# A change to a kernel

A Trainium2 kernel in Tile for eight cores. Each change is traced through the code before it is run; then its result is given, and at the end why.

## The inputs

From the reference program:

~~~python
kernel_name = 'mk_adaln_d1_jaxref_r8_e65401'
~~~

The reference program's inputs, by name, type and shape, before any split over the cores:

~~~text
L0_attn_x: bfloat16 [2, 1024, 256]
L0_attn_slope_rate: bfloat16 [16, 1, 1]
L0_attn_W_qkvu: bfloat16 [1024, 256]
L0_attn_W_out: bfloat16 [256, 256]
L0_ffn_wg: bfloat16 [8, 256]
L0_ffn_sh_gate: bfloat16 [512, 256]
L0_ffn_sh_up: bfloat16 [512, 256]
L0_ffn_sh_down: bfloat16 [256, 512]
L0_ffn_ex_gate: bfloat16 [8, 512, 256]
L0_ffn_ex_up: bfloat16 [8, 512, 256]
L0_ffn_ex_down: bfloat16 [8, 256, 512]
L0_c: bfloat16 [2, 256]
L0_wmod: bfloat16 [256, 1536]
~~~

## The kernel

This version passes the check below. Parts that the changes do not touch are left out, as marked.

~~~python
import concourse.bass as bass
from concourse import mybir
BF = mybir.dt.bfloat16
F32 = mybir.dt.float32
AL = mybir.AluOpType
AF = mybir.ActivationFunctionType
AX = mybir.AxisListType
RG = [list(range(8))]
ET = mybir.EngineType
C = 96
ALL = ("core_a", "core_b", "hbm")
def input_shard_spec():
    return {
        "L0_attn_x": ("core_a", ("core_b", "hbm"), None),
        "L0_c": ("core_a", None),
        "L0_ffn_sh_gate": (ALL, None),
        "L0_ffn_sh_up": (ALL, None),
        "L0_ffn_sh_down": (ALL, None),
        "L0_ffn_ex_gate": (ALL, None, None),
        "L0_ffn_ex_up": (ALL, None, None),
        "L0_ffn_ex_down": (ALL, None, None),
    }
def kernel(tc, ins, outs):
    nc = tc.nc
    V, S, G, T = nc.vector, nc.scalar, nc.gpsimd, nc.tensor
    out = outs[0][:].rearrange("b n d -> (b n) d").rearrange("(r t p) d -> p r t d", r=8, t=2)
    with tc.sbuf_pool(name="sb", bufs=1) as sb, tc.sbuf_pool(name="wk", bufs=3) as wk, tc.psum_pool(
        name="ps", bufs=7
    ) as ps, tc.psum_pool(name="pf", bufs=1) as pf, tc.manual_schedule(engines={ET.PE, ET.Activation, ET.DVE, ET.Pool}):
        def tl(shape, dt, name):
            return sb.tile(shape, dt, name=name)
        def bank(dt=F32):
            return ps.tile([128, 512 if dt == F32 else 1024], dt, name="bank", tag="bank")
# ... lines 34 to 41 left out
        eg = tl([128, 4, 256], BF, "eg")
# ... lines 43 to 48 left out
        D = nc.sync.dma_start
        D(out=x[:], in_=ins["L0_attn_x"][0].rearrange("(t p) d -> p t d", p=128))
        S.dma_start(out=sB[:], in_=ins["L0_attn_slope_rate"][:].rearrange("h a b -> (a b) h").to_broadcast([128, 16]))
        S.dma_start(out=cT[:], in_=ins["L0_c"][0].rearrange("(k p) -> p k", p=128))
# ... lines 53 to 67 left out
        G.memset(one16[:], 1.0)
        ones = tl([128, 128], F32, "ones")
        G.memset(ones[:], 1.0)
        idb = tl([128, 128], BF, "idb")
        G.affine_select(out=idb[:], in_=ones[:], pattern=[[1, 128]], compare_op=AL.is_equal, fill=0.0, base=0, channel_multiplier=-1)
        jm = tl([128, 2], F32, "jm")
        G.iota(jm[:], pattern=[[128, 2]], base=-255, channel_multiplier=1, allow_small_or_imprecise_dtypes=True)
# ... lines 75 to 78 left out
        G.affine_select(out=bd0[:], in_=ones[:, 0:8], pattern=[[-16, 8]], compare_op=AL.is_ge, fill=0.0, base=0, channel_multiplier=1)
        G.affine_select(out=bd[:], in_=bd0[:], pattern=[[16, 8]], compare_op=AL.is_ge, fill=0.0, base=15, channel_multiplier=-1)
# ... lines 81 to 83 left out
        G.affine_select(out=tim[:], in_=ti[:], pattern=[[1, 128]], compare_op=AL.is_ge, fill=1e30, base=0, channel_multiplier=-1)
        ip1 = tl([128, 128], F32, "ip1")
        G.iota(ip1[:], pattern=[[1, 128]], base=1, channel_multiplier=0, allow_small_or_imprecise_dtypes=True)
        lnh = tl([128, 1], F32, "lnh")
        G.memset(lnh[:], -0.6931471805599453)
        def warm(n):
            p = bank()
            for _ in range(n):
                T.matmul(p[:], lhsT=one16[:, 0:128], rhs=one16[:], start=True, stop=True)
        warm(8)
        def ln_stats(src, i, mv):
            st = wk.tile([128, 6], F32, name="st")
            V.bn_stats(out=st[:], in_=src)
            V.bn_aggr(out=mv[:, i, :], in_=st[:])
# ... lines 98 to 102 left out
        V.tensor_scalar(out=ve1[:], in0=mv1[:, :, 1], scalar1=1e-5, scalar2=None, op0=AL.add)
        targ = tl([128, 16, 128], F32, "targ")
        DT = tl([128, 16, 128], BF, "DT")
        def dta(lo, hi):
            n = hi - lo
            G.tensor_tensor(out=targ[:, lo:hi], in0=tim[:].unsqueeze(1).to_broadcast([128, n, 128]), in1=sB[:, lo:hi].unsqueeze(2).to_broadcast([128, n, 128]), op=AL.mult)
        def dtx(lo, hi):
            S.activation(out=DT[:, lo:hi, :], in_=targ[:, lo:hi], func=AF.Exp, scale=-1.0)
        dta(0, 4)
# ... lines 112 to 115 left out
        nsP = tl([128, 2], F32, "nsP")
# ... lines 117 to 122 left out
        S.activation(out=th0[:], in_=cT[:], func=AF.Tanh, scale=0.5)
        V.tensor_scalar(out=th0[:], in0=th0[:], scalar1=0.5, scalar2=0.5, op0=AL.mult, op1=AL.add)
        V.tensor_tensor(out=sel[:], in0=sB[:].rearrange("p (a h) -> p a h", a=2), in1=bd[:].unsqueeze(1).to_broadcast([128, 2, 8]), op=AL.mult)
        V.tensor_tensor(out=sc[:], in0=th0[:], in1=cT[:], op=AL.mult)
        V.tensor_reduce(out=nsP[:], in_=sel[:], axis=AX.X, op=AL.add, negate=True)
        V.tensor_copy(out=sch[:], in_=sc[:])
        V.tensor_reduce(out=par[:], in_=bd[:].rearrange("p (h two) -> p two h", two=2), axis=AX.X, op=AL.add)
        V.tensor_tensor(out=scl[:], in0=sc[:], in1=sch[:], op=AL.subtract)
        V.tensor_scalar(out=par[:], in0=par[:], scalar1=0.25, scalar2=None, op0=AL.mult)
        G.tensor_tensor(out=rs1[:], in0=ve1[:], in1=mhalf[:], op=AL.pow)
# ... lines 133 to 135 left out
        S.activation(out=e128[:], in_=nsP[:], func=AF.Exp, scale=128.0)
# ... lines 137 to 142 left out
        G.affine_select(out=dm1[:], in_=dm0[:], pattern=[[1, 8], [-1, 8]], compare_op=AL.is_ge, fill=1e30, base=-1, channel_multiplier=0)
# ... lines 144 to 147 left out
        dta(12, 16)
        om256 = tl([128, 128], F32, "om256")
        G.memset(om256[:], 1.0 / 256)
        tri = tl([128, 128], BF, "tri")
        G.affine_select(out=tri[:], in_=ones[:], pattern=[[1, 128]], compare_op=AL.is_gt, fill=0.0, base=0, channel_multiplier=-1)
        wqT = tl([128, 2, 1024], BF, "wqT")
        SC = lambda out, in_: S.copy(out, in_)
        VC = V.tensor_copy
        def wtrans(lo, hi, ev_=VC):
            n = (hi - lo) * 128
            p = bank(BF)
            for k in range(2):
                for t in range(lo, hi):
                    T.transpose(p[:, k * n + (t - lo) * 128 : k * n + (t - lo) * 128 + 128], wq[:, t, k * 128 : k * 128 + 128], idb[:])
            ev_(out=wqT[:, :, lo * 128 : hi * 128], in_=p[:, 0 : 2 * n].rearrange("p (k c) -> p k c", k=2))
        mod = tl([128, 4, 2], F32, "mod")
        def modcols(mp, i, m, both):
            for j in range(2):
                n = 0
                for k in range(2):
                    for c_ in ((sch, scl) if both else (sch,)):
                        T.matmul(mp[:, i * 2 + j : i * 2 + j + 1], lhsT=wm[:, k, m * 256 + j * 128 : m * 256 + j * 128 + 128], rhs=c_[:, k : k + 1], start=n == 0, stop=k == 1 and (c_ is scl or not both))
                        n += 1
        def tr4(src, p):
            for b in range(2):
                for k in range(2):
                    T.transpose(p[:, k * 256 + b * 128 : k * 256 + b * 128 + 128], src[:, b, k * 128 : k * 128 + 128], idb[:])
        wtrans(2, 6, SC)
        dtx(4, 8)
        mp = bank()
        modcols(mp, 0, 0, False)
        modcols(mp, 1, 1, False)
        V.tensor_copy(out=mod[:, 0, :], in_=mp[:, 0:2])
        V.tensor_scalar(out=mod[:, 1, :], in0=mp[:, 2:4], scalar1=1.0, scalar2=None, op0=AL.add)
        pxt = bank(BF)
        tr4(xn, pxt)
        hT = tl([128, 2, 256], BF, "hT")
        for k in range(2):
            V.tensor_scalar(out=hT[:, k, :], in0=pxt[:, k * 256 : k * 256 + 256], scalar1=mod[:, 1, k : k + 1], scalar2=mod[:, 0, k : k + 1], op0=AL.mult, op1=AL.add)
        wtrans(0, 2)
        ks = tl([128, 2, 256], BF, "ks")
        thk = tl([128, 2, 256], F32, "thk")
        vn = tl([128, 2, 256], BF, "vn")
        kvp = []
        for b in range(2):
            p = bank()
            kvp.append(p)
            for k in range(2):
                T.matmul(p[:], lhsT=hT[:, k, b * 128 : b * 128 + 128], rhs=wqT[:, k, 256:768], start=k == 0, stop=k == 1)
        qdec = tl([128, 2, 128], BF, "qdec")
        ctab = tl([128, 2, 64], F32, "ctab")
        for hf in range(2):
            S.activation(out=qdec[:, hf, :], in_=ip1[:], func=AF.Exp, scale=nsP[:, hf : hf + 1], bias=lnh[:])
        for b in range(2):
            S.activation(out=thk[:, b, :], in_=kvp[b][:, 0:256], func=AF.Tanh, scale=0.5)
            V.tensor_copy(out=vn[:, b, :], in_=kvp[b][:, 256:512])
        qTp, kTp = bank(), bank()
        for z, p in ((0, qTp), (1, kTp)):
            for hf in range(2):
                for k in range(2):
                    T.matmul(p[:, hf * 256 : hf * 256 + 256], lhsT=wqT[:, k, z * 256 + hf * 128 : z * 256 + hf * 128 + 128], rhs=hT[:, k, :], start=k == 0, stop=k == 1)
        thq = tl([128, 2, 512], F32, "thq")
        for z, p in ((0, qTp), (1, kTp)):
            S.activation(out=thq[:, z, :], in_=p[:], func=AF.Tanh, scale=0.5)
        dtx(8, 12)
        dtx(12, 16)
        for hf in range(2):
            S.activation(out=ctab[:, hf, :], in_=dm[:].rearrange("p a b -> p (a b)"), func=AF.Exp, scale=nsP[:, hf : hf + 1])
        ev = [tl([128, 6, 8, 64], BF, "ev0")] + [tl([128, 8, 1024], BF, f"ev{i}") for i in (1, 2, 3)]
        my = [tl([128, 384], BF, "my0")] + [tl([128, 1024], BF, f"my{i}") for i in (1, 2, 3)]
        kva = tl([128, 8, 32], F32, "kva")
        PH = ((0, 128), (128, 256))
        om = [tl([128, 2, h1 - h0], BF, f"om{h0}") for h0, h1 in PH]
        oa = tl([128, 8, 2, 256], BF, "oa")
        PAT = "R p f -> S p R f"
        with tc.collective(replica_groups=RG, shared_outs=[e[:] for e in ev] + [kva[:]] + [oa[:]], sems=5 + len(PH)) as cc:
            def bcast(i, dst, src, pat=PAT):
                inc = cc.remote_dma_broadcast_einops(dst, src, remote_sem=cc.sems[i], repeat=pat)
                cc.wait_inc(cc.sems[i], inc, acquire=[dst])
            kd = tl([128, 3, 256], BF, "kd")
            hd = "p (h d) -> p h d"
            def kdm(i, b, j):
                V.scalar_tensor_tensor(
                    out=kd[:, i, :].rearrange(hd, h=16), in0=ks[:, b, :].rearrange(hd, h=16), scalar=0.5,
                    in1=kdec[:, j, :].unsqueeze(2).to_broadcast([128, 16, 16]), op0=AL.mult, op1=AL.mult)
            mp = bank()
            for i, m in enumerate((2, 5, 3, 4)):
                modcols(mp, i, m, i < 2)
            gm = tl([128, 8], F32, "gm")
            ga4 = tl([128, 4], F32, "ga4")
            gs4 = tl([128, 4], F32, "gs4")
            gv = tl([128, 4], F32, "gv")
            V.tensor_copy(out=gm[:], in_=mp[:, 0:8])
            V.scalar_tensor_tensor(out=ga4[:], in0=gm[:, 0:4], scalar=-1.0, in1=gm[:, 0:4], op0=AL.mult, op1=AL.max)
            V.tensor_scalar(out=gs4[:], in0=gm[:, 0:4], scalar1=0.0, scalar2=0.5, op0=AL.is_ge, op1=AL.subtract)
            V.tensor_scalar(out=ga4[:], in0=ga4[:], scalar1=0.25, scalar2=2.0, op0=AL.max, op1=AL.mult)
            V.tensor_tensor(out=gv[:], in0=ga4[:], in1=gs4[:], op=AL.mult)
            V.tensor_copy(out=mod[:, 2, :], in_=gm[:, 4:6])
            V.tensor_scalar(out=mod[:, 3, :], in0=gm[:, 6:8], scalar1=1.0, scalar2=None, op0=AL.add)
            for b in range(2):
                V.scalar_tensor_tensor(out=ks[:, b, :], in0=thk[:, b, :], scalar=1.0, in1=kvp[b][:, 0:256], op0=AL.add, op1=AL.mult)
                kdm(b, b, b)
            kdm(2, 0, 1)
            qs = tl([128, 2, 256], BF, "qs")
            kT = tl([128, 2, 256], BF, "kT")
            qe = tl([128, 2, 2, 256], BF, "qe")
            qd = tl([128, 2, 256], BF, "qd")
            fl2 = "p a b -> p (a b)"
            V.scalar_tensor_tensor(out=qs[:].rearrange(fl2), in0=thq[:, 0, :], scalar=1.0, in1=qTp[:], op0=AL.add, op1=AL.mult)
            lp = bank()
            for hf in range(2):
                c = slice(hf * 128, hf * 128 + 128)
                for b in range(2):
                    T.matmul(lp[:, c], lhsT=kd[:, b, c], rhs=vn[:, b, c], start=b == 0, stop=b == 1)
# ... lines 262 to 267 left out
            V.scalar_tensor_tensor(out=kT[:].rearrange(fl2), in0=thq[:, 1, :], scalar=1.0, in1=kTp[:], op0=AL.add, op1=AL.mult)
            for z in range(2):
                V.tensor_scalar(out=qe[:, z], in0=qs[:], scalar1=par[:, z : z + 1], scalar2=None, op0=AL.mult)
            G.tensor_tensor(out=qd[:].rearrange("p f (b i) -> p f b i", b=2), in0=qs[:].rearrange("p f (b i) -> p f b i", b=2),
                            in1=qdec[:].unsqueeze(2).to_broadcast([128, 2, 2, 128]), op=AL.mult)
            p = bank(BF)
            for k in range(2):
                T.transpose(p[:, k * 64 : k * 64 + 64], shg[:, k * 128 : k * 128 + 128], idb[0:64, 0:64])
# ... lines 276 to 279 left out
            bcast(0, ev[0][:], my[0][:].rearrange("p (q f) -> p q f", q=6), "R p q f -> S p q R f")
            def ewt(i, w):
                p = bank(BF)
                if i < 3:
                    for k in range(2):
                        for t in range(4):
                            T.transpose(p[:, k * 512 + t * 128 : k * 512 + t * 128 + 128], w[:, t, k * 128 : k * 128 + 128], idb[:])
                else:
                    for t in range(4):
                        for j in range(2):
                            T.transpose(p[:, t * 256 + j * 128 : t * 256 + j * 128 + 128], w[:, j, t * 128 : t * 128 + 128], idb[:])
                return p
            acc = pf.tile([128, 512], F32, name="acc", tag="acc")
            P = tl([128, 2, 16, 128], BF, "P")
            hv = lambda t: t.rearrange("p (f i w) t -> p i f w t", f=2, i=4)
            v4 = "p (f w t) -> p f w t"
            def smm(b):
                ps4 = [bank() for _ in range(4)]
                for i in range(4):
                    for f in range(2):
                        r0 = 32 * i
                        T.matmul(ps4[i][:, f * 256 : f * 256 + 256], lhsT=kT[r0 : r0 + 32, f, b * 128 : b * 128 + 128], rhs=qe[r0 : r0 + 32, :, f, b * 128 : b * 128 + 128], start=True, stop=True, tile_position=(r0, 0))
                return ps4
            def smask(b, ps4, via):
                for i in range(4):
                    o, d = hv(P[:, b])[:, i], hv(DT[:])[:, i]
                    if via[i] == "D":
                        V.tensor_tensor(out=o, in0=ps4[i][:].rearrange(v4, f=2, w=2), in1=d, op=AL.mult)
                    else:
                        s16 = wk.tile([128, 512], BF, name="s16")
                        S.copy(s16[:], ps4[i][:])
                        (V if via[i] == "A" else G).tensor_tensor(out=o, in0=s16[:].rearrange(v4, f=2, w=2), in1=d, op=AL.mult)
            def intra(b):
                for h in range(16):
                    T.matmul(acc[:, b * 256 + h * 16 : b * 256 + h * 16 + 16], lhsT=P[:, b, h, :], rhs=vn[:, b, h * 16 : h * 16 + 16], start=b == 0 and h == 0, stop=False, skip_group_check=True)
            s0 = smm(0)
            smask(0, s0, "DAAA")
            pw = ewt(1, eg)
            S.copy(my[1][:], pw[:])
            bcast(1, ev[1][:], my[1][:])
            l0 = bank()
            for hf in range(2):
                c = slice(hf * 128, hf * 128 + 128)
                T.matmul(l0[:, c], lhsT=kd[:, 2, c], rhs=vn[:, 0, c], start=True, stop=True)
            L0m = tl([128, 2, 8, 16], F32, "L0m")
            V.tensor_tensor(out=L0m[:], in0=l0[:, 0:256].rearrange("p (a h e) -> p a h e", a=2, h=8), in1=bdb, op=AL.mult)
            s1 = smm(1)
            intra(0)
            pid = V.partition_id()
            coef = tl([128, 2, 8], F32, "coef")
            V.tensor_copy(out=coef[:], in_=ctab[:, :, bass.ds(pid * 8, 8)])
            S0 = tl([128, 2, 16], F32, "S0")
            sm = tl([128, 2, 16, 8], F32, "sm")
            V.tensor_tensor(out=sm[:], in0=kva[:].rearrange("p r (a e) -> p a e r", a=2), in1=coef[:].unsqueeze(2).to_broadcast([128, 2, 16, 8]), op=AL.mult)
            V.tensor_reduce(out=S0[:], in_=sm[:], axis=AX.X, op=AL.add)
            Sd = tl([128, 2, 2, 8, 16], BF, "Sd")
            V.tensor_tensor(out=Sd[:, 0], in0=S0[:].unsqueeze(2).to_broadcast([128, 2, 8, 16]), in1=bdb, op=AL.mult)
            fl = "p h e -> p (h e)"
            smask(1, s1, "ADAA")
            for hf in range(2):
                V.scalar_tensor_tensor(out=Sd[:, 1, hf].rearrange(fl), in0=Sd[:, 0, hf].rearrange(fl), scalar=e128[:, hf : hf + 1], in1=L0m[:, hf].rearrange(fl), op0=AL.mult, op1=AL.add)
            un = tl([128, 2, 256], BF, "un")
            wtrans(6, 8)
            pun = bank()
            for b in range(2):
                for k in range(2):
                    T.matmul(pun[:, b * 256 : b * 256 + 256], lhsT=hT[:, k, b * 128 : b * 128 + 128], rhs=wqT[:, k, 768:1024], start=k == 0, stop=k == 1)
            S.copy(un[:].rearrange(fl2), pun[:])
            pw = ewt(2, eu)
            S.copy(my[2][:], pw[:])
            bcast(2, ev[2][:], my[2][:])
            def inter(b):
                for hf in range(2):
                    T.matmul(acc[:, b * 256 + hf * 128 : b * 256 + hf * 128 + 128], lhsT=qd[:, hf, b * 128 : b * 128 + 128], rhs=Sd[:, b, hf].rearrange(fl), start=False, stop=True, skip_group_check=True)
            inter(0)
            wos = tl([128, 2, 256], BF, "wos")
            woT = tl([128, 2, 256], BF, "woT")
            for t in range(2):
                S.mul(wos[:, t, :], wo[:, t, :], gv[:, t : t + 1])
            gdg = tl([128, 2, 128], F32, "gdg")
            for j in range(2):
                G.tensor_scalar(out=gdg[:, j, :], in0=idb[:], scalar1=gv[:, 2 + j : 3 + j], scalar2=None, op0=AL.mult)
            intra(1)
            inter(1)
            p = bank(BF)
            for k in range(2):
                for t in range(2):
                    T.transpose(p[:, k * 256 + t * 128 : k * 256 + t * 128 + 128], wos[:, t, k * 128 : k * 128 + 128], idb[:])
            S.copy(woT[:].rearrange(fl2), p[:, 0:512])
            S.preload_act_table(AF.Silu)
            x1 = tl([128, 2, 256], F32, "x1")
            x1s = tl([128, 2, 2, 256], BF, "x1s")
            mv2 = tl([128, 2, 2], F32, "mv2")
            ve2 = tl([128, 2], F32, "ve2")
            rs2 = tl([128, 2], F32, "rs2")
# ... lines 375 to 380 left out
            junk = tl([128, 2, 256], F32, "junk")
            aps = []
            for b in range(2):
                V.tensor_tensor(out=uo[:, b, :], in0=acc[:, b * 256 : b * 256 + 256], in1=un[:, b, :], op=AL.mult)
                S.activation(out=junk[:, b, :], in_=acc[:, b * 256 : b * 256 + 256], func=AF.Square, accum_out=ss[:, b : b + 1])
                V.tensor_scalar(out=rq[:, b : b + 1], in0=ss[:, b : b + 1], scalar1=1.0 / 256, scalar2=1e-6, op0=AL.mult, op1=AL.add)
                G.tensor_tensor(out=rr[:, b : b + 1], in0=rq[:, b : b + 1], in1=mhalf[:, 0:1], op=AL.pow)
                pt = bank(BF)
                for k in range(2):
                    T.transpose(pt[:, k * 128 : k * 128 + 128], uo[:, b, k * 128 : k * 128 + 128], idb[:])
                SC(out=uT[:, b, :], in_=pt[:, 0:256])
                ap = bank()
                aps.append(ap)
                for k in range(2):
                    T.matmul(ap[:, 0:256], lhsT=uT[:, b, k * 128 : k * 128 + 128], rhs=woT[:, k, :], start=k == 0, stop=k == 1)
            wgT = tl([128, 2, 8], F32, "wgT")
            wgs = tl([128, 2, 8], F32, "wgs")
            wgc = tl([128, 2, 8], F32, "wgc")
            wgh = tl([128, 2, 2, 8], BF, "wgh")
            sbb = tl([128, 2, 128], F32, "sbb")
            bias = tl([128, 8], F32, "bias")
            gbB = tl([128, 256], F32, "gbB")
            p = bank(BF)
            for k in range(2):
                T.transpose(p[:, k * 8 : k * 8 + 8], wg[:, k * 128 : k * 128 + 128], idb[0:8, 0:8])
            V.tensor_copy(out=wgT[:], in_=p[:, 0:16].rearrange("p (k d) -> p k d", k=2))
            V.tensor_tensor(out=wgs[:], in0=wgT[:], in1=mod[:, 3, :].unsqueeze(2).to_broadcast([128, 2, 8]), op=AL.mult)
            V.tensor_copy(out=sbb[:], in_=mod[:, 2, :].unsqueeze(2).to_broadcast([128, 2, 128]))
            p = bank()
            for k in range(2):
                T.matmul(p[:, 0:8], lhsT=om256[:], rhs=wgs[:, k, :], start=k == 0, stop=k == 1)
            for k in range(2):
                T.matmul(p[:, 8:16], lhsT=sbb[:, k, :], rhs=wgT[:, k, :], start=k == 0, stop=k == 1)
            for b in range(2):
                V.scalar_tensor_tensor(out=x1[:, b, :], in0=aps[b][:, 0:256], scalar=rr[:, b : b + 1], in1=x[:, b, :], op0=AL.mult, op1=AL.add)
                S.copy(x1s[:, 0, b, :], x1[:, b, :])
                ln_stats(x1[:, b, :], b, mv2)
            V.tensor_scalar(out=ve2[:], in0=mv2[:, :, 1], scalar1=1e-5, scalar2=None, op0=AL.add)
            G.tensor_tensor(out=rs2[:], in0=ve2[:], in1=mhalf[:], op=AL.pow)
            V.tensor_tensor(out=wgc[:], in0=wgs[:], in1=p[:, 0:8].unsqueeze(1).to_broadcast([128, 2, 8]), op=AL.subtract)
            V.tensor_copy(out=bias[:], in_=p[:, 8:16])
            V.tensor_copy(out=wgh[:, 0], in_=wgc[:])
            V.tensor_tensor(out=wgh[:, 1], in0=wgc[:], in1=wgh[:, 0], op=AL.subtract)
            for b in range(2):
                V.tensor_tensor(out=x1s[:, 1, b, :], in0=x1[:, b, :], in1=x1s[:, 0, b, :], op=AL.subtract)
            iot = tl([128, C, 8], BF, "iot")
            G.iota(iot[:], pattern=[[1, C], [0, 8]], base=-256, channel_multiplier=0, allow_small_or_imprecise_dtypes=True)
            x1T = tl([128, 2, 2, 256], BF, "x1T")
            for z in range(2):
                p = bank(BF)
                tr4(x1s[:, z], p)
                (SC if z == 0 else VC)(out=x1T[:, z].rearrange(fl2), in_=p[:, 0:512])
            lg = bank()
            for b in range(2):
                for q, (z, w) in enumerate(((0, 0), (0, 1), (1, 0))):
                    for k in range(2):
                        T.matmul(lg[:, b * 8 : b * 8 + 8], lhsT=x1T[:, z, k, b * 128 : b * 128 + 128], rhs=wgh[:, w, k, :], start=q == 0 and k == 0, stop=q == 2 and k == 1)
            xh = tl([128, 2, 256], BF, "xh")
            V.scalar_tensor_tensor(out=nmr[:], in0=mv2[:, :, 0], scalar=-1.0, in1=rs2[:], op0=AL.mult, op1=AL.mult)
            for b in range(2):
                S.activation(out=xh[:, b, :], in_=x1[:, b, :], func=AF.Identity, scale=rs2[:, b : b + 1], bias=nmr[:, b : b + 1])
            lgs = tl([128, 2, 8], F32, "lgs")
            m8 = tl([128, 2, 8], F32, "m8")
# ... lines 444 to 478 left out
            def shared_gu(t2):
                pg, pu = bank(), bank()
                for i, p in ((0, pg), (1, pu)):
                    for t in range(2):
                        T_ = t2 * 2 + t
                        for k in range(2):
                            T.matmul(p[:, t * 256 : t * 256 + 256], lhsT=ev[0][:, i * 2 + k, 2 * T_ : 2 * T_ + 2, :].rearrange("p a b -> p (a b)"), rhs=h2T[:, k, :], start=k == 0, stop=k == 1)
                sg = wk.tile([128, 512], BF, name="sg")
                S.activation(out=sg[:], in_=pg[:], func=AF.Silu)
                return lambda: V.tensor_tensor(out=hs[:, t2 * 2 : t2 * 2 + 2, :].rearrange(fl2), in0=pu[:], in1=sg[:], op=AL.mult)
# ... lines 489 to 493 left out
            CH = C // 2
# ... lines 495 to 506 left out
            def expert_gu(e):
                pg, pu = bank(), bank()
                for i, p in ((0, pg), (1, pu)):
                    for t in range(4):
                        for k in range(2):
                            T.matmul(p[:, t * C : t * C + C], lhsT=ev[1 + i][:, e, k * 512 + t * 128 : k * 512 + t * 128 + 128], rhs=xg[:, k, e, :], start=k == 0, stop=k == 1)
                sg = wk.tile([128, 512], BF, name="sg")
                S.activation(out=sg[:, 0 : 4 * C], in_=pg[:, 0 : 4 * C], func=AF.Silu)
                V.tensor_tensor(out=hh[:, e, :], in0=pu[:, 0 : 4 * C], in1=sg[:, 0 : 4 * C], op=AL.mult)
            ohT = tl([C, 2, 8, 128], BF, "ohT")
            fin = pf.tile([128, 512], F32, name="fin", tag="acc")
            for e in range(3):
                expert_gu(e)
            for b in range(2):
# ... lines 521 to 529 left out
                expert_gu(e)
            for b in range(2):
                for t in range(4):
                    T.matmul(fin[:, b * 256 : b * 256 + 256], lhsT=hs[:, t, b * 128 : b * 128 + 128], rhs=ev[0][:, 4 + t // 2, :, (t % 2) * 32 : (t % 2) * 32 + 32], start=b == 0 and t == 0, stop=False, skip_group_check=True)
            incs = []
            ft = tl([128, 2, 256], F32, "ft")
            for n, (h0, h1) in enumerate(PH):
                w = h1 - h0
                ys = []
                def scatter(e, y):
                    for b in range(2):
                        T.matmul(fin[:, b * 256 + h0 : b * 256 + h1], lhsT=ohT[:, b, e, :], rhs=y, start=False, stop=e == 7 and n == len(PH) - 1, skip_group_check=True)
                for e2 in range(4):
                    p = bank()
                    for e in (2 * e2, 2 * e2 + 1):
                        for t in range(4):
                            T.matmul(p[0:C, (e % 2) * w : (e % 2) * w + w], lhsT=hh[:, e, t * C : t * C + C], rhs=ev[3][:, e, t * 256 + h0 : t * 256 + h1], start=t == 0, stop=t == 3)
                    y = wk.tile([C, 2 * w], BF, name="y", bufs=4)
                    (SC if e2 % 2 == 0 else VC)(out=y[:], in_=p[0:C, 0 : 2 * w])
                    ys.append(y)
                    if e2:
                        for e in (0, 1):
                            scatter(2 * e2 - 2 + e, ys[e2 - 1][:, e * w : e * w + w])
                for e in (0, 1):
                    scatter(6 + e, ys[3][:, e * w : e * w + w])
                fv = fin[:].rearrange("p (b d) -> p b d", b=2)[:, :, h0:h1]
                V.tensor_tensor(out=ft[:, :, h0:h1], in0=fv, in1=gbB[:, h0:h1].unsqueeze(1).to_broadcast([128, 2, w]), op=AL.mult)
                V.tensor_tensor(out=om[n][:], in0=ft[:, :, h0:h1], in1=x1[:, :, h0:h1], op=AL.add)
                incs.append(cc.remote_dma_broadcast_einops(oa[:, :, :, h0:h1], om[n][:], remote_sem=cc.sems[5 + n], repeat="R p t d -> S p R t d"))
            for n, inc in enumerate(incs):
                cc.wait_inc(cc.sems[5 + n], inc, acquire=[oa[:, :, :, PH[n][0] : PH[n][1]]])
            for b in range(2):
                nc.sync.dma_start(out=out[:, :, b, :], in_=oa[:, :, b, :])
~~~

## The check

Each version is built for the chip and then run in the instruction-level simulator with its race detector on. The run must end, and the outputs must be finite and agree with the reference within bounds. A version can fail by a data race, a semaphore race, a deadlock, NaN or inf, wrong values, a read of memory that it has not written, or a refusal by the build. The simulator fills memory that was never written with NaN and refuses most reads of bytes that still belong to an earlier tile. Tile gives a tile its slot at its first write; tiles of one tag take their slots in the order in which the code first writes them, while other ready work may be reordered; a deadlock over slots is found when the kernel is built. The race detector takes semaphore waits and drains, with what follows from them, as order. Queue order serves between TensorE's matmuls and transposes, except in the row-tile case below; on another engine it does not order a compute instruction's write after an earlier compute instruction's read, whatever the distance. It also counts as data races, when nothing orders them, two engines on one PSUM bank and 32-partition quadrant, reads included; two matmuls from different row tiles of one tiling mode into one bank and quadrant; and two Pool instructions in which different Q7 cores both read or both write the same 16 partitions, the cores being counted from each operand's start partition. A wait on an engine's compute instruction covers its earlier compute instructions. Most reads of SBUF or PSUM bytes last written under another tensor's name are refused, padding included.

## Change 1, to the kernel above

~~~diff
--- before.py
+++ after.py
@@ -25,7 +25,7 @@
     V, S, G, T = nc.vector, nc.scalar, nc.gpsimd, nc.tensor
     out = outs[0][:].rearrange("b n d -> (b n) d").rearrange("(r t p) d -> p r t d", r=8, t=2)
     with tc.sbuf_pool(name="sb", bufs=1) as sb, tc.sbuf_pool(name="wk", bufs=3) as wk, tc.psum_pool(
-        name="ps", bufs=7
+        name="ps", bufs=6
     ) as ps, tc.psum_pool(name="pf", bufs=1) as pf, tc.manual_schedule(engines={ET.PE, ET.Activation, ET.DVE, ET.Pool}):
         def tl(shape, dt, name):
             return sb.tile(shape, dt, name=name)
@@ -68,6 +68,7 @@
         G.memset(one16[:], 1.0)
         ones = tl([128, 128], F32, "ones")
         G.memset(ones[:], 1.0)
+        idf = tl([128, 128], F32, "idf")
         idb = tl([128, 128], BF, "idb")
         G.affine_select(out=idb[:], in_=ones[:], pattern=[[1, 128]], compare_op=AL.is_equal, fill=0.0, base=0, channel_multiplier=-1)
         jm = tl([128, 2], F32, "jm")
@@ -148,6 +149,7 @@
         dta(12, 16)
         om256 = tl([128, 128], F32, "om256")
         G.memset(om256[:], 1.0 / 256)
+        G.affine_select(out=idf[:], in_=ones[:], pattern=[[1, 128]], compare_op=AL.is_equal, fill=0.0, base=0, channel_multiplier=-1)
         tri = tl([128, 128], BF, "tri")
         G.affine_select(out=tri[:], in_=ones[:], pattern=[[1, 128]], compare_op=AL.is_gt, fill=0.0, base=0, channel_multiplier=-1)
         wqT = tl([128, 2, 1024], BF, "wqT")
@@ -186,33 +188,32 @@
             V.tensor_scalar(out=hT[:, k, :], in0=pxt[:, k * 256 : k * 256 + 256], scalar1=mod[:, 1, k : k + 1], scalar2=mod[:, 0, k : k + 1], op0=AL.mult, op1=AL.add)
         wtrans(0, 2)
         ks = tl([128, 2, 256], BF, "ks")
-        thk = tl([128, 2, 256], F32, "thk")
+        thk = tl([128, 512], F32, "thk")
         vn = tl([128, 2, 256], BF, "vn")
-        kvp = []
-        for b in range(2):
-            p = bank()
-            kvp.append(p)
-            for k in range(2):
-                T.matmul(p[:], lhsT=hT[:, k, b * 128 : b * 128 + 128], rhs=wqT[:, k, 256:768], start=k == 0, stop=k == 1)
         qdec = tl([128, 2, 128], BF, "qdec")
         ctab = tl([128, 2, 64], F32, "ctab")
-        for hf in range(2):
-            S.activation(out=qdec[:, hf, :], in_=ip1[:], func=AF.Exp, scale=nsP[:, hf : hf + 1], bias=lnh[:])
-        for b in range(2):
-            S.activation(out=thk[:, b, :], in_=kvp[b][:, 0:256], func=AF.Tanh, scale=0.5)
-            V.tensor_copy(out=vn[:, b, :], in_=kvp[b][:, 256:512])
-        qTp, kTp = bank(), bank()
+        thq = tl([128, 2, 512], F32, "thq")
+        fl2 = "p a b -> p (a b)"
+        def natural(p, c):
+            for b in range(2):
+                for k in range(2):
+                    T.matmul(p[:, b * 256 : b * 256 + 256], lhsT=hT[:, k, b * 128 : b * 128 + 128], rhs=wqT[:, k, c * 256 : c * 256 + 256], start=k == 0, stop=k == 1)
+        kp, vp, qTp, kTp = bank(), bank(), bank(), bank()
+        natural(kp, 1)
+        natural(vp, 2)
+        S.activation(out=thk[:], in_=kp[:], func=AF.Tanh, scale=0.5)
+        S.copy(vn[:].rearrange(fl2), vp[:])
         for z, p in ((0, qTp), (1, kTp)):
             for hf in range(2):
                 for k in range(2):
                     T.matmul(p[:, hf * 256 : hf * 256 + 256], lhsT=wqT[:, k, z * 256 + hf * 128 : z * 256 + hf * 128 + 128], rhs=hT[:, k, :], start=k == 0, stop=k == 1)
-        thq = tl([128, 2, 512], F32, "thq")
-        for z, p in ((0, qTp), (1, kTp)):
             S.activation(out=thq[:, z, :], in_=p[:], func=AF.Tanh, scale=0.5)
         dtx(8, 12)
         dtx(12, 16)
         for hf in range(2):
             S.activation(out=ctab[:, hf, :], in_=dm[:].rearrange("p a b -> p (a b)"), func=AF.Exp, scale=nsP[:, hf : hf + 1])
+        for hf in range(2):
+            S.activation(out=qdec[:, hf, :], in_=ip1[:], func=AF.Exp, scale=nsP[:, hf : hf + 1], bias=lnh[:])
         ev = [tl([128, 6, 8, 64], BF, "ev0")] + [tl([128, 8, 1024], BF, f"ev{i}") for i in (1, 2, 3)]
         my = [tl([128, 384], BF, "my0")] + [tl([128, 1024], BF, f"my{i}") for i in (1, 2, 3)]
         kva = tl([128, 8, 32], F32, "kva")
@@ -220,7 +221,7 @@
         om = [tl([128, 2, h1 - h0], BF, f"om{h0}") for h0, h1 in PH]
         oa = tl([128, 8, 2, 256], BF, "oa")
         PAT = "R p f -> S p R f"
-        with tc.collective(replica_groups=RG, shared_outs=[e[:] for e in ev] + [kva[:]] + [oa[:]], sems=5 + len(PH)) as cc:
+        with tc.collective(replica_groups=RG, shared_outs=[e[:] for e in ev] + [kva[:]] + [oa[:]], sems=8) as cc:
             def bcast(i, dst, src, pat=PAT):
                 inc = cc.remote_dma_broadcast_einops(dst, src, remote_sem=cc.sems[i], repeat=pat)
                 cc.wait_inc(cc.sems[i], inc, acquire=[dst])
@@ -230,30 +231,17 @@
                 V.scalar_tensor_tensor(
                     out=kd[:, i, :].rearrange(hd, h=16), in0=ks[:, b, :].rearrange(hd, h=16), scalar=0.5,
                     in1=kdec[:, j, :].unsqueeze(2).to_broadcast([128, 16, 16]), op0=AL.mult, op1=AL.mult)
-            mp = bank()
-            for i, m in enumerate((2, 5, 3, 4)):
-                modcols(mp, i, m, i < 2)
-            gm = tl([128, 8], F32, "gm")
-            ga4 = tl([128, 4], F32, "ga4")
-            gs4 = tl([128, 4], F32, "gs4")
-            gv = tl([128, 4], F32, "gv")
-            V.tensor_copy(out=gm[:], in_=mp[:, 0:8])
-            V.scalar_tensor_tensor(out=ga4[:], in0=gm[:, 0:4], scalar=-1.0, in1=gm[:, 0:4], op0=AL.mult, op1=AL.max)
-            V.tensor_scalar(out=gs4[:], in0=gm[:, 0:4], scalar1=0.0, scalar2=0.5, op0=AL.is_ge, op1=AL.subtract)
-            V.tensor_scalar(out=ga4[:], in0=ga4[:], scalar1=0.25, scalar2=2.0, op0=AL.max, op1=AL.mult)
-            V.tensor_tensor(out=gv[:], in0=ga4[:], in1=gs4[:], op=AL.mult)
-            V.tensor_copy(out=mod[:, 2, :], in_=gm[:, 4:6])
-            V.tensor_scalar(out=mod[:, 3, :], in0=gm[:, 6:8], scalar1=1.0, scalar2=None, op0=AL.add)
-            for b in range(2):
-                V.scalar_tensor_tensor(out=ks[:, b, :], in0=thk[:, b, :], scalar=1.0, in1=kvp[b][:, 0:256], op0=AL.add, op1=AL.mult)
-                kdm(b, b, b)
-            kdm(2, 0, 1)
             qs = tl([128, 2, 256], BF, "qs")
             kT = tl([128, 2, 256], BF, "kT")
             qe = tl([128, 2, 2, 256], BF, "qe")
             qd = tl([128, 2, 256], BF, "qd")
-            fl2 = "p a b -> p (a b)"
+            V.scalar_tensor_tensor(out=ks[:].rearrange(fl2), in0=thk[:], scalar=1.0, in1=kp[:], op0=AL.add, op1=AL.mult)
+            for b in range(2):
+                kdm(b, b, b)
             V.scalar_tensor_tensor(out=qs[:].rearrange(fl2), in0=thq[:, 0, :], scalar=1.0, in1=qTp[:], op0=AL.add, op1=AL.mult)
+            mp = bank()
+            for i, m in enumerate((2, 5, 3, 4)):
+                modcols(mp, i, m, i < 2)
             lp = bank()
             for hf in range(2):
                 c = slice(hf * 128, hf * 128 + 128)
@@ -268,8 +256,7 @@
             V.scalar_tensor_tensor(out=kT[:].rearrange(fl2), in0=thq[:, 1, :], scalar=1.0, in1=kTp[:], op0=AL.add, op1=AL.mult)
             for z in range(2):
                 V.tensor_scalar(out=qe[:, z], in0=qs[:], scalar1=par[:, z : z + 1], scalar2=None, op0=AL.mult)
-            G.tensor_tensor(out=qd[:].rearrange("p f (b i) -> p f b i", b=2), in0=qs[:].rearrange("p f (b i) -> p f b i", b=2),
-                            in1=qdec[:].unsqueeze(2).to_broadcast([128, 2, 2, 128]), op=AL.mult)
+            wtrans(6, 8, SC)
             p = bank(BF)
             for k in range(2):
                 T.transpose(p[:, k * 64 : k * 64 + 64], shg[:, k * 128 : k * 128 + 128], idb[0:64, 0:64])
@@ -289,7 +276,12 @@
                         for j in range(2):
                             T.transpose(p[:, t * 256 + j * 128 : t * 256 + j * 128 + 128], w[:, j, t * 128 : t * 128 + 128], idb[:])
                 return p
-            acc = pf.tile([128, 512], F32, name="acc", tag="acc")
+            pw = ewt(1, eg)
+            V.tensor_copy(out=my[1][:], in_=pw[:])
+            bcast(1, ev[1][:], my[1][:])
+            G.tensor_tensor(out=qd[:].rearrange("p f (b i) -> p f b i", b=2), in0=qs[:].rearrange("p f (b i) -> p f b i", b=2),
+                            in1=qdec[:].unsqueeze(2).to_broadcast([128, 2, 2, 128]), op=AL.mult)
+            acc = [pf.tile([128, 512], F32, name=f"acc{b}", tag=f"acc{b}") for b in range(2)]
             P = tl([128, 2, 16, 128], BF, "P")
             hv = lambda t: t.rearrange("p (f i w) t -> p i f w t", f=2, i=4)
             v4 = "p (f w t) -> p f w t"
@@ -308,23 +300,27 @@
                     else:
                         s16 = wk.tile([128, 512], BF, name="s16")
                         S.copy(s16[:], ps4[i][:])
-                        (V if via[i] == "A" else G).tensor_tensor(out=o, in0=s16[:].rearrange(v4, f=2, w=2), in1=d, op=AL.mult)
+                        V.tensor_tensor(out=o, in0=s16[:].rearrange(v4, f=2, w=2), in1=d, op=AL.mult)
             def intra(b):
                 for h in range(16):
-                    T.matmul(acc[:, b * 256 + h * 16 : b * 256 + h * 16 + 16], lhsT=P[:, b, h, :], rhs=vn[:, b, h * 16 : h * 16 + 16], start=b == 0 and h == 0, stop=False, skip_group_check=True)
+                    T.matmul(acc[b][:, h * 16 : h * 16 + 16], lhsT=P[:, b, h, :], rhs=vn[:, b, h * 16 : h * 16 + 16], start=h == 0, stop=False, skip_group_check=True)
+            def inter(b):
+                for hf in range(2):
+                    T.matmul(acc[b][:, hf * 128 : hf * 128 + 128], lhsT=qd[:, hf, b * 128 : b * 128 + 128], rhs=Sd[:, b, hf].rearrange(fl), start=False, stop=True, skip_group_check=True)
+            un = tl([128, 2, 256], BF, "un")
             s0 = smm(0)
             smask(0, s0, "DAAA")
-            pw = ewt(1, eg)
-            S.copy(my[1][:], pw[:])
-            bcast(1, ev[1][:], my[1][:])
+            pun = bank()
+            natural(pun, 3)
+            S.copy(un[:].rearrange(fl2), pun[:])
+            kdm(2, 0, 1)
             l0 = bank()
             for hf in range(2):
                 c = slice(hf * 128, hf * 128 + 128)
                 T.matmul(l0[:, c], lhsT=kd[:, 2, c], rhs=vn[:, 0, c], start=True, stop=True)
+            intra(0)
+            s1 = smm(1)
             L0m = tl([128, 2, 8, 16], F32, "L0m")
-            V.tensor_tensor(out=L0m[:], in0=l0[:, 0:256].rearrange("p (a h e) -> p a h e", a=2, h=8), in1=bdb, op=AL.mult)
-            s1 = smm(1)
-            intra(0)
             pid = V.partition_id()
             coef = tl([128, 2, 8], F32, "coef")
             V.tensor_copy(out=coef[:], in_=ctab[:, :, bass.ds(pid * 8, 8)])
@@ -332,43 +328,47 @@
             sm = tl([128, 2, 16, 8], F32, "sm")
             V.tensor_tensor(out=sm[:], in0=kva[:].rearrange("p r (a e) -> p a e r", a=2), in1=coef[:].unsqueeze(2).to_broadcast([128, 2, 16, 8]), op=AL.mult)
             V.tensor_reduce(out=S0[:], in_=sm[:], axis=AX.X, op=AL.add)
+            V.tensor_tensor(out=L0m[:], in0=l0[:, 0:256].rearrange("p (a h e) -> p a h e", a=2, h=8), in1=bdb, op=AL.mult)
             Sd = tl([128, 2, 2, 8, 16], BF, "Sd")
+            fl = "p h e -> p (h e)"
             V.tensor_tensor(out=Sd[:, 0], in0=S0[:].unsqueeze(2).to_broadcast([128, 2, 8, 16]), in1=bdb, op=AL.mult)
-            fl = "p h e -> p (h e)"
-            smask(1, s1, "ADAA")
+            inter(0)
+            smask(1, s1, "AADA")
             for hf in range(2):
                 V.scalar_tensor_tensor(out=Sd[:, 1, hf].rearrange(fl), in0=Sd[:, 0, hf].rearrange(fl), scalar=e128[:, hf : hf + 1], in1=L0m[:, hf].rearrange(fl), op0=AL.mult, op1=AL.add)
-            un = tl([128, 2, 256], BF, "un")
-            wtrans(6, 8)
-            pun = bank()
-            for b in range(2):
-                for k in range(2):
-                    T.matmul(pun[:, b * 256 : b * 256 + 256], lhsT=hT[:, k, b * 128 : b * 128 + 128], rhs=wqT[:, k, 768:1024], start=k == 0, stop=k == 1)
-            S.copy(un[:].rearrange(fl2), pun[:])
+            iot = tl([128, C, 8], BF, "iot")
             pw = ewt(2, eu)
             S.copy(my[2][:], pw[:])
-            bcast(2, ev[2][:], my[2][:])
-            def inter(b):
-                for hf in range(2):
-                    T.matmul(acc[:, b * 256 + hf * 128 : b * 256 + hf * 128 + 128], lhsT=qd[:, hf, b * 128 : b * 128 + 128], rhs=Sd[:, b, hf].rearrange(fl), start=False, stop=True, skip_group_check=True)
-            inter(0)
+            gm = tl([128, 8], F32, "gm")
+            ga4 = tl([128, 4], F32, "ga4")
+            gs4 = tl([128, 4], F32, "gs4")
+            gv = tl([128, 4], F32, "gv")
+            S.copy(gm[:], mp[:, 0:8])
+            G.tensor_scalar(out=ga4[:], in0=gm[:, 0:4], scalar1=-1.0, scalar2=None, op0=AL.mult)
+            G.tensor_tensor(out=ga4[:], in0=gm[:, 0:4], in1=ga4[:], op=AL.max)
+            G.tensor_scalar(out=gs4[:], in0=gm[:, 0:4], scalar1=0.0, scalar2=0.5, op0=AL.is_ge, op1=AL.subtract)
+            G.tensor_scalar(out=ga4[:], in0=ga4[:], scalar1=0.25, scalar2=2.0, op0=AL.max, op1=AL.mult)
+            G.tensor_tensor(out=gv[:], in0=ga4[:], in1=gs4[:], op=AL.mult)
+            G.tensor_copy(out=mod[:, 2, :], in_=gm[:, 4:6])
+            G.tensor_scalar(out=mod[:, 3, :], in0=gm[:, 6:8], scalar1=1.0, scalar2=None, op0=AL.add)
             wos = tl([128, 2, 256], BF, "wos")
             woT = tl([128, 2, 256], BF, "woT")
             for t in range(2):
                 S.mul(wos[:, t, :], wo[:, t, :], gv[:, t : t + 1])
+            pw = bank(BF)
+            for k in range(2):
+                for t in range(2):
+                    T.transpose(pw[:, k * 256 + t * 128 : k * 256 + t * 128 + 128], wos[:, t, k * 128 : k * 128 + 128], idb[:])
+            S.copy(woT[:].rearrange(fl2), pw[:, 0:512])
+            bcast(2, ev[2][:], my[2][:])
+            G.iota(iot[:], pattern=[[1, C], [0, 8]], base=-256, channel_multiplier=0, allow_small_or_imprecise_dtypes=True)
             gdg = tl([128, 2, 128], F32, "gdg")
             for j in range(2):
                 G.tensor_scalar(out=gdg[:, j, :], in0=idb[:], scalar1=gv[:, 2 + j : 3 + j], scalar2=None, op0=AL.mult)
             intra(1)
             inter(1)
-            p = bank(BF)
-            for k in range(2):
-                for t in range(2):
-                    T.transpose(p[:, k * 256 + t * 128 : k * 256 + t * 128 + 128], wos[:, t, k * 128 : k * 128 + 128], idb[:])
-            S.copy(woT[:].rearrange(fl2), p[:, 0:512])
-            S.preload_act_table(AF.Silu)
             x1 = tl([128, 2, 256], F32, "x1")
-            x1s = tl([128, 2, 2, 256], BF, "x1s")
+            x1T = tl([128, 2, 2, 128], F32, "x1T")
             mv2 = tl([128, 2, 2], F32, "mv2")
             ve2 = tl([128, 2], F32, "ve2")
             rs2 = tl([128, 2], F32, "rs2")
@@ -381,14 +381,14 @@
             junk = tl([128, 2, 256], F32, "junk")
             aps = []
             for b in range(2):
-                V.tensor_tensor(out=uo[:, b, :], in0=acc[:, b * 256 : b * 256 + 256], in1=un[:, b, :], op=AL.mult)
-                S.activation(out=junk[:, b, :], in_=acc[:, b * 256 : b * 256 + 256], func=AF.Square, accum_out=ss[:, b : b + 1])
+                V.tensor_tensor(out=uo[:, b, :], in0=acc[b][:, 0:256], in1=un[:, b, :], op=AL.mult)
+                S.activation(out=junk[:, b, :], in_=acc[b][:, 0:256], func=AF.Square, accum_out=ss[:, b : b + 1])
+                pt = bank(BF)
+                for k in range(2):
+                    T.transpose(pt[:, k * 128 : k * 128 + 128], uo[:, b, k * 128 : k * 128 + 128], idb[:])
+                SC(out=uT[:, b, :], in_=pt[:, 0:256])
                 V.tensor_scalar(out=rq[:, b : b + 1], in0=ss[:, b : b + 1], scalar1=1.0 / 256, scalar2=1e-6, op0=AL.mult, op1=AL.add)
                 G.tensor_tensor(out=rr[:, b : b + 1], in0=rq[:, b : b + 1], in1=mhalf[:, 0:1], op=AL.pow)
-                pt = bank(BF)
-                for k in range(2):
-                    T.transpose(pt[:, k * 128 : k * 128 + 128], uo[:, b, k * 128 : k * 128 + 128], idb[:])
-                SC(out=uT[:, b, :], in_=pt[:, 0:256])
                 ap = bank()
                 aps.append(ap)
                 for k in range(2):
@@ -396,47 +396,38 @@
             wgT = tl([128, 2, 8], F32, "wgT")
             wgs = tl([128, 2, 8], F32, "wgs")
             wgc = tl([128, 2, 8], F32, "wgc")
-            wgh = tl([128, 2, 2, 8], BF, "wgh")
             sbb = tl([128, 2, 128], F32, "sbb")
             bias = tl([128, 8], F32, "bias")
             gbB = tl([128, 256], F32, "gbB")
             p = bank(BF)
             for k in range(2):
                 T.transpose(p[:, k * 8 : k * 8 + 8], wg[:, k * 128 : k * 128 + 128], idb[0:8, 0:8])
-            V.tensor_copy(out=wgT[:], in_=p[:, 0:16].rearrange("p (k d) -> p k d", k=2))
-            V.tensor_tensor(out=wgs[:], in0=wgT[:], in1=mod[:, 3, :].unsqueeze(2).to_broadcast([128, 2, 8]), op=AL.mult)
-            V.tensor_copy(out=sbb[:], in_=mod[:, 2, :].unsqueeze(2).to_broadcast([128, 2, 128]))
+            S.copy(wgT[:].rearrange(fl2), p[:, 0:16])
+            G.tensor_tensor(out=wgs[:], in0=wgT[:], in1=mod[:, 3, :].unsqueeze(2).to_broadcast([128, 2, 8]), op=AL.mult)
+            G.tensor_copy(out=sbb[:], in_=mod[:, 2, :].unsqueeze(2).to_broadcast([128, 2, 128]))
             p = bank()
             for k in range(2):
                 T.matmul(p[:, 0:8], lhsT=om256[:], rhs=wgs[:, k, :], start=k == 0, stop=k == 1)
             for k in range(2):
                 T.matmul(p[:, 8:16], lhsT=sbb[:, k, :], rhs=wgT[:, k, :], start=k == 0, stop=k == 1)
+            V.tensor_tensor(out=wgc[:], in0=wgs[:], in1=p[:, 0:8].unsqueeze(1).to_broadcast([128, 2, 8]), op=AL.subtract)
+            V.tensor_copy(out=bias[:], in_=p[:, 8:16])
+            S.preload_act_table(AF.Silu)
+            lg = bank()
             for b in range(2):
                 V.scalar_tensor_tensor(out=x1[:, b, :], in0=aps[b][:, 0:256], scalar=rr[:, b : b + 1], in1=x[:, b, :], op0=AL.mult, op1=AL.add)
-                S.copy(x1s[:, 0, b, :], x1[:, b, :])
                 ln_stats(x1[:, b, :], b, mv2)
+                p = bank()
+                for k in range(2):
+                    T.transpose(p[:, k * 128 : k * 128 + 128], x1[:, b, k * 128 : k * 128 + 128], idf[:])
+                S.copy(x1T[:, b].rearrange(fl2), p[:, 0:256])
             V.tensor_scalar(out=ve2[:], in0=mv2[:, :, 1], scalar1=1e-5, scalar2=None, op0=AL.add)
             G.tensor_tensor(out=rs2[:], in0=ve2[:], in1=mhalf[:], op=AL.pow)
-            V.tensor_tensor(out=wgc[:], in0=wgs[:], in1=p[:, 0:8].unsqueeze(1).to_broadcast([128, 2, 8]), op=AL.subtract)
-            V.tensor_copy(out=bias[:], in_=p[:, 8:16])
-            V.tensor_copy(out=wgh[:, 0], in_=wgc[:])
-            V.tensor_tensor(out=wgh[:, 1], in0=wgc[:], in1=wgh[:, 0], op=AL.subtract)
-            for b in range(2):
-                V.tensor_tensor(out=x1s[:, 1, b, :], in0=x1[:, b, :], in1=x1s[:, 0, b, :], op=AL.subtract)
-            iot = tl([128, C, 8], BF, "iot")
-            G.iota(iot[:], pattern=[[1, C], [0, 8]], base=-256, channel_multiplier=0, allow_small_or_imprecise_dtypes=True)
-            x1T = tl([128, 2, 2, 256], BF, "x1T")
-            for z in range(2):
-                p = bank(BF)
-                tr4(x1s[:, z], p)
-                (SC if z == 0 else VC)(out=x1T[:, z].rearrange(fl2), in_=p[:, 0:512])
-            lg = bank()
-            for b in range(2):
-                for q, (z, w) in enumerate(((0, 0), (0, 1), (1, 0))):
-                    for k in range(2):
-                        T.matmul(lg[:, b * 8 : b * 8 + 8], lhsT=x1T[:, z, k, b * 128 : b * 128 + 128], rhs=wgh[:, w, k, :], start=q == 0 and k == 0, stop=q == 2 and k == 1)
             xh = tl([128, 2, 256], BF, "xh")
             V.scalar_tensor_tensor(out=nmr[:], in0=mv2[:, :, 0], scalar=-1.0, in1=rs2[:], op0=AL.mult, op1=AL.mult)
+            for b in range(2):
+                for k in range(2):
+                    T.matmul(lg[:, b * 8 : b * 8 + 8], lhsT=x1T[:, b, k, :], rhs=wgc[:, k, :], start=k == 0, stop=k == 1)
             for b in range(2):
                 S.activation(out=xh[:, b, :], in_=x1[:, b, :], func=AF.Identity, scale=rs2[:, b : b + 1], bias=nmr[:, b : b + 1])
             lgs = tl([128, 2, 8], F32, "lgs")
@@ -514,7 +505,7 @@
                 S.activation(out=sg[:, 0 : 4 * C], in_=pg[:, 0 : 4 * C], func=AF.Silu)
                 V.tensor_tensor(out=hh[:, e, :], in0=pu[:, 0 : 4 * C], in1=sg[:, 0 : 4 * C], op=AL.mult)
             ohT = tl([C, 2, 8, 128], BF, "ohT")
-            fin = pf.tile([128, 512], F32, name="fin", tag="acc")
+            fin = [pf.tile([128, 512], F32, name=f"fin{b}", tag=f"acc{b}") for b in range(2)]
             for e in range(3):
                 expert_gu(e)
             for b in range(2):
@@ -530,15 +521,14 @@
                 expert_gu(e)
             for b in range(2):
                 for t in range(4):
-                    T.matmul(fin[:, b * 256 : b * 256 + 256], lhsT=hs[:, t, b * 128 : b * 128 + 128], rhs=ev[0][:, 4 + t // 2, :, (t % 2) * 32 : (t % 2) * 32 + 32], start=b == 0 and t == 0, stop=False, skip_group_check=True)
-            incs = []
+                    T.matmul(fin[b][:, 0:256], lhsT=hs[:, t, b * 128 : b * 128 + 128], rhs=ev[0][:, 4 + t // 2, :, (t % 2) * 32 : (t % 2) * 32 + 32], start=t == 0, stop=False, skip_group_check=True)
+            incs, cuts = [], []
             ft = tl([128, 2, 256], F32, "ft")
             for n, (h0, h1) in enumerate(PH):
                 w = h1 - h0
                 ys = []
-                def scatter(e, y):
-                    for b in range(2):
-                        T.matmul(fin[:, b * 256 + h0 : b * 256 + h1], lhsT=ohT[:, b, e, :], rhs=y, start=False, stop=e == 7 and n == len(PH) - 1, skip_group_check=True)
+                def scatter(e, y, b):
+                    T.matmul(fin[b][:, h0:h1], lhsT=ohT[:, b, e, :], rhs=y, start=False, stop=e == 7 and n == len(PH) - 1, skip_group_check=True)
                 for e2 in range(4):
                     p = bank()
                     for e in (2 * e2, 2 * e2 + 1):
@@ -549,14 +539,21 @@
                     ys.append(y)
                     if e2:
                         for e in (0, 1):
-                            scatter(2 * e2 - 2 + e, ys[e2 - 1][:, e * w : e * w + w])
-                for e in (0, 1):
-                    scatter(6 + e, ys[3][:, e * w : e * w + w])
-                fv = fin[:].rearrange("p (b d) -> p b d", b=2)[:, :, h0:h1]
-                V.tensor_tensor(out=ft[:, :, h0:h1], in0=fv, in1=gbB[:, h0:h1].unsqueeze(1).to_broadcast([128, 2, w]), op=AL.mult)
-                V.tensor_tensor(out=om[n][:], in0=ft[:, :, h0:h1], in1=x1[:, :, h0:h1], op=AL.add)
-                incs.append(cc.remote_dma_broadcast_einops(oa[:, :, :, h0:h1], om[n][:], remote_sem=cc.sems[5 + n], repeat="R p t d -> S p R t d"))
-            for n, inc in enumerate(incs):
-                cc.wait_inc(cc.sems[5 + n], inc, acquire=[oa[:, :, :, PH[n][0] : PH[n][1]]])
-            for b in range(2):
-                nc.sync.dma_start(out=out[:, :, b, :], in_=oa[:, :, b, :])
+                            for b in range(2):
+                                scatter(2 * e2 - 2 + e, ys[e2 - 1][:, e * w : e * w + w], b)
+                for b in range(2):
+                    for e in (0, 1):
+                        scatter(6 + e, ys[3][:, e * w : e * w + w], b)
+                    V.tensor_tensor(out=ft[:, b, h0:h1], in0=fin[b][:, h0:h1], in1=gbB[:, h0:h1], op=AL.mult)
+                    V.tensor_tensor(out=om[n][:, b, :], in0=ft[:, b, h0:h1], in1=x1[:, b, h0:h1], op=AL.add)
+                    if n:
+                        cuts.append((b, b + 1, n))
+                if n == 0:
+                    cuts.append((0, 2, n))
+                for b0, b1, n_ in cuts[len(incs) :]:
+                    d = oa[:, :, b0:b1, h0:h1]
+                    incs.append((d, cc.remote_dma_broadcast_einops(d, om[n][:, b0:b1, :], remote_sem=cc.sems[5 + len(incs)], repeat="R p t d -> S p R t d")))
+            for i, (d, inc) in enumerate(incs):
+                cc.wait_inc(cc.sems[5 + i], inc, acquire=[d])
+                if i:
+                    nc.sync.dma_start(out=out[:, :, i - 1, :], in_=oa[:, :, i - 1, :])
~~~

### Trace

1. The hunks in order.
 - `ps` goes from 7 bufs to 6.
 - `idf` (F32 identity) is added and written by Pool after `om256`.
 - The projections are rewritten. `natural` fills `kp` and `vp`, `thk` becomes [128,512], ACT evacuates `vn`, and the `qdec` activations move after `ctab`.
 - `sems` becomes 8.
 - The gate block (`gm`, `ga4`, `gs4`, `gv`, `mod[:,2:4]`) leaves DVE and later returns on ACT and Pool. The `modcols` matmuls into `mp` stay early. `kdm(2,0,1)` moves later.
 - `wtrans(6,8,SC)`, `ewt(1)` with `bcast(1)`, and `natural(pun,3)` move earlier; `qd` moves after `bcast(1)`.
 - `acc` and `fin` become two tiles each, under tags `acc0` and `acc1`.
 - `inter(0)`, the wos transposes, `bcast(2)` and `iot` are reordered.
 - The router uses F32 `x1T` and `wgc` in place of the bf16 split `x1s`/`wgh`.
 - The output goes out in three broadcasts, with the stores interleaved with the waits.

2. PSUM space. Six `bank` slots plus one each for `acc0` and `acc1` make 8 banks of 2 KiB, the whole of PSUM. The tiles named `fin0` and `fin1` carry the same tags, so they add no banks.

3. Slot deadlock: can `mp`, now read only by `S.copy(gm[:], mp[:, 0:8])` after `smask(1, ...)`, starve the pool? Slots come from a free pool at first write. Live at `lp`: `kp, vp, qTp, kTp, mp, lp`, which is 6. `vp` is freed by an ACT copy, `kp` by `ks` and `qTp` by `qs`. None of these needs a later bank, since `qs` and `ks` precede the `lp` work on DVE.
 - The `wtrans(6,8)`, shared and `ewt(1)` banks are evacuated as they come. At `smm(0)`, 4 banks plus `mp` make 5, and `pun` makes 6.
 - `l0` needs one slot. `s0[0]` is read directly by DVE and `s0[1..3]` by ACT, both ahead of anything that needs `l0`.
 - At `smm(1)`, `mp` + `l0` + 4 = 6, exactly full. This needs all of `s0` and `pun` read, and those reads depend only on earlier work.
 - `ewt(2)` needs a seventh. `L0m` reads `l0` on DVE before `smask(1)`. Ahead of it are the `kva` ops, which wait for a broadcast issued much earlier.
 The count fits with nothing to spare and no cycle.

4. Engine-order cycles. PE has `intra(0)`, `smm(1)`, `inter(0)`, `ewt(2)`, wos transposes, `intra(1)`. `inter(0)` needs `qd` (Pool, after `bcast(1)`) and `Sd[:,0]` (DVE, before `smask(1)`). If Pool's queue holds the `bcast(1)` wait, that wait needs only `my[1]` from every core, copied by DVE before `smask(0)`. ACT does `my[2]`, `gm`, then `wos`; `wos` waits on Pool's `gv`, and Pool's `gv` waits only on `gm`. `bcast(2)` comes after `gv` in the code. No edge runs back.

5. Projections. `natural(kp, 1)` reads `wqT[:, k, 256:512]` and `natural(vp, 2)` reads 512:768, the two halves of the former 256:768. In each bank b=0 finishes k=0,1 before the b=1 `start` clears the bank's bits, so only a completed group loses its bits. `ks` flat is (1+thk)*kp with b*256 columns, matching `ks[:, b, :]`. `pun` uses 768:1024, written by the earlier `wtrans(6, 8, SC)`. `SC` takes `out` and `in_` by name, as `ev_` calls it.

6. Names. `fl2` now stands before its first use. `inter` refers to `Sd` and `fl`, both assigned before `inter(0)` is called. `un` is allocated before its copy. The last `p` read by `wgc` and `bias` is the om256 bank, because the rebinding loop comes after them. The unprinted parts could mention `wgh` or `x1s`; that cannot be judged here.

7. Accumulators. `intra(b)` sets `start` at h=0. By the Trainium skill's page on PSUM, that clears the whole 2 KiB bank's bits on the quadrants, so h=1..15 overwrite their own columns and `inter` then adds. With one bank per b, the former `b == 0 and` condition must go, and it did. `fin[b]` has `start=t == 0` over all 256 columns, after which scatters add to 0:128 and 128:256. DVE reads of `fin[0]` while PE scatters into `fin[1]` fall in different banks. Same-bank pairs are ordered by Tile's tracking.

8. Gate block on Pool. `gm` is SBUF, so Pool touches no PSUM. max(g,-g), then max 0.25 and times 2, then times (is_ge minus 0.5): the same arithmetic as before. All operands start at partition 0, so each Q7 core stays on its own 16 partitions. `mod[:,2:4]` has its printed readers at `sbb` and `wgs`, later on Pool. The Trainium skill does not say that these ALU ops are barred on Pool.

9. Router. `T.transpose(p[...], x1[...], idf[:])` has F32 input, F32 identity and F32 bank, as the output dtype rule asks. `x1T[:, b, k, :]` is [d, token], and `wgc[:, k, :]` is [d, 8]. Groups per b are sequential in `lg`: k=0 start, k=1 stop. Full F32 replaces a three-term bf16 split, so top-k should be no worse. Live banks are `ap0, ap1`, the om256 bank, one transpose bank and `lg`: within 6. F32 matmuls already run with `om256`.

10. SBUF. `idf` adds 512 B, `x1s` frees 2048 B and `x1T` stays 2048 B, so the sum falls.

11. Output. n=0: `cuts` = [(0,2,0)], `incs` empty, one broadcast on sem 5. n=1: `cuts` gains (0,1,1) and (1,2,1); the slice from 1 gives two broadcasts on sems 6 and 7. Eight semaphores suffice. Could the first store read `oa` too early? It sits at i=1, after waits on sems 5 and 6, which cover both halves of b=0. At i=2 sem 7 completes b=1. The writes for b=1 still arriving during the first store touch other bytes. Each semaphore carries one broadcast, so no wait can be met by another's increments.

12. `ys` uses 4 bufs per n. All scatters of `ys[3]` for both b come before the next n's first `y`, so slots free in order. `s16` (3 bufs) is freed by DVE, which waits on nothing behind ACT.

13. Weighing. No fault follows from the printed lines. The riskiest new access is the long-lived `mp` with six slots, closed by `L0m` reading `l0` ahead of `smask(1, s1, "AADA")`. What risk remains lies in the unprinted lines and in Pool's operand rules. The forecast is a pass.

Verdict before the run: it passes the check (chance of passing: 80 in 100).

### Result

The version was refused by the build.

~~~text
AssertionError: tensor_tensor on nc.gpsimd: max with in0 dt.float32, in1 dt.float32 and out dt.float32 has no Pool-engine datapath: with a floating-point out the Pool engine runs only pow, or add, subtract and mult on floating-point inputs (neuron-cc: NCC_IBIR766 "the Pool engine only supports pow/add/subtract/mult for float TensorTensor", or NCC_IXCG966 / NCC_IXCG083 when in0 is a 32- or 64-bit integer); use nc.vector.tensor_tensor
~~~

## Trying a fix

The message refuses a `tensor_tensor` on `nc.gpsimd`: `max` with both inputs and the output in `dt.float32`. With a floating-point output, Pool runs only pow, add, subtract and mult there. The one printed match is `G.tensor_tensor(out=ga4[:], in0=gm[:, 0:4], in1=ga4[:], op=AL.max)`; `gm` and `ga4` are F32. The change set it off by moving the gate block to Pool and splitting the former DVE `scalar_tensor_tensor`. Step 8 checked the arithmetic and partitions but wrongly let the operation through. A repair has to supply the magnitude by an allowed operation. `gs4` is plus or minus 0.5, so `gm * gs4` is half the magnitude; a floor of 0.125 and a factor of 4.0 then give the former value. This keeps the block off DVE. The other printed Pool `tensor_tensor` calls use mult or pow.

~~~diff
--- before.py
+++ after.py
@@ -345,8 +345,7 @@
             gv = tl([128, 4], F32, "gv")
             S.copy(gm[:], mp[:, 0:8])
-            G.tensor_scalar(out=ga4[:], in0=gm[:, 0:4], scalar1=-1.0, scalar2=None, op0=AL.mult)
-            G.tensor_tensor(out=ga4[:], in0=gm[:, 0:4], in1=ga4[:], op=AL.max)
             G.tensor_scalar(out=gs4[:], in0=gm[:, 0:4], scalar1=0.0, scalar2=0.5, op0=AL.is_ge, op1=AL.subtract)
-            G.tensor_scalar(out=ga4[:], in0=ga4[:], scalar1=0.25, scalar2=2.0, op0=AL.max, op1=AL.mult)
+            G.tensor_tensor(out=ga4[:], in0=gm[:, 0:4], in1=gs4[:], op=AL.mult)
+            G.tensor_scalar(out=ga4[:], in0=ga4[:], scalar1=0.125, scalar2=4.0, op0=AL.max, op1=AL.mult)
             G.tensor_tensor(out=gv[:], in0=ga4[:], in1=gs4[:], op=AL.mult)
             G.tensor_copy(out=mod[:, 2, :], in_=gm[:, 4:6])
~~~

The refused `max` becomes a mult, which the message allows, and every new constant is a power of two, so `gv` keeps its value. No tile, bank or semaphore is added, and Pool runs one instruction fewer. The `is_ge` and scalar `max` in Pool's `tensor_scalar` calls are not named by the message but remain unproven. The build stopped early, so a slot or race fault may still be hidden, chiefly with `mp` held in six slots. Chance of passing: 73 in 100.

The patched version passed the check.

The run confirms that the rewritten magnitude builds and meets the check, `is_ge` and the scalar `max` in Pool's `tensor_scalar` calls included; the patched version was not run on a chip. The patch cures the fault for the check: the refused operation is gone from the program, the gate block stays on Pool, and nothing of the change is given up. No other printed line needs the same mend.

## Why change 1 failed

The rule comes from the message; it restricts Pool's two-tensor form and not the form with immediates, for the moved `G.tensor_scalar` calls with `AL.max` and `AL.is_ge` pass. Before the change the magnitude was taken by `V.scalar_tensor_tensor(out=ga4[:], ..., op0=AL.mult, op1=AL.max)`, on DVE, which that rule does not touch.

On a chip. The build refuses this version, so no program exists and nothing reaches a chip.

The trace in hindsight. Step 8 failed. It compared only the arithmetic of "max(g,-g)" and tested the operands only for PSUM and partitions; whether Pool accepts each operation in its two-tensor form was left unsettled and taken as permission. The printed code gave a warning: every printed two-tensor Pool operation of the kernel before the change uses `AL.mult` or `AL.pow`, while each printed max is on DVE. `G.tensor_tensor` with `AL.max` was a new pairing of engine, form and operation that nothing printed supported.

Step 13 was false in saying that no fault follows from the printed lines, since the refused call is printed. It did name Pool's operand rules as leftover risk but ranked the `mp` slot pressure above them.

Step 3 was not at fault. The six slots are full at `smm(1)`, and the bank of `l0` comes free once `L0m` has read it, with no need of `ewt(2)`, as the step said; the patched version keeps that code and passes.

To carry over. When a change moves a float elementwise block from DVE to Pool, check each two-tensor operation by itself: the builder accepts float-output `tensor_tensor` on Pool only for pow, and for add, subtract and mult on floating-point inputs, so a two-tensor max must stay on another engine or be rewritten.
